# A change to a kernel

A Trainium2 kernel in raw Bass. Each change is traced through the code before it is run; then its result is given, and at the end why.

## The inputs

From the reference program:

~~~python
kernel_name = 'mk_vit_tower_d1_tok_img256_r4_ecae91'
~~~

The reference program's inputs, by name, type and shape:

~~~text
x: float32 [32, 64, 64, 1]
L0_tok_p_w: float32 [3, 32]
L0_tok_p_b: float32 [32]
L0_tok_fw1: float32 [4, 32, 32, 12, 12, 2]
L0_tok_fw2: float32 [4, 32, 32, 12, 12, 2]
L0_tok_w_w: float32 [4, 32, 32]
L0_tok_w_b: float32 [4, 32]
L0_tok_bn_g: float32 [4, 32]
L0_tok_bn_b: float32 [4, 32]
L0_tok_q_w: float32 [32, 1]
L0_tok_q_b: float32 [1]
L0_attn_W_qkv: float32 [192, 64]
L0_attn_b_qkv: float32 [192]
L0_attn_kln_w: float32 [16, 1, 4]
L0_attn_kln_b: float32 [16, 1, 4]
L0_attn_vln_w: float32 [16, 1, 4]
L0_attn_vln_b: float32 [16, 1, 4]
L0_attn_W_proj: float32 [64, 64]
L0_attn_b_proj: float32 [64]
L0_ffn_Wr: float32 [64, 64]
L0_ffn_br: float32 [64]
L0_ffn_W1: float32 [64, 64, 128]
L0_ffn_b1: float32 [64, 128]
L0_ffn_W2: float32 [64, 128, 64]
L0_ffn_b2: float32 [64, 64]
~~~

## The kernel

This version passes the check below. Parts that the changes do not touch are left out, as marked.

~~~python
import concourse.bass as bass
from concourse import mybir
from contextlib import ExitStack
import numpy as np
B, S, CH, LAYERS = 32, 64, 32, 4
QG, JN = 4, 8
KX, KY = 24, 12
KG = KX // QG
GM = KG * KY * 2
NPIX = S * S
CW = 512
NC = NPIX // CW
YF = KY * 2
XB = 4
EPS = 1e-5
# ... lines 16 to 21 left out
def constants():
# ... lines 23 to 35 left out
    use = np.array([1.0] * 16 + [0.0] * 8 + [1.0] * 8)[:, None] / S
# ... lines 37 to 64 left out
    mask = np.kron(np.eye(16), np.ones((4, 4))) / S
# ... lines 66 to 68 left out
    out = dict(tri=tri, pid=pid, fxs=fxs.reshape(128, 128), fyw=fyw.reshape(128, 64), txs=txs.reshape(128, 256), tyx=tyx.reshape(128, 128),
               ident=np.eye(128), avg=avg, grid=grid, mask=mask, iota=iota,
               f1=f1.reshape(128, 96), f2=f2.reshape(128, 24), gs=gs.reshape(12, GM), tyl=tyl.reshape(128, 128), txl=txl.reshape(128, 256))
    return {k: np.ascontiguousarray(v.astype(np.float32)) for k, v in out.items()}
def vit_tower(nc, x, lift_w, fw, w_w, scales, q_w, q_b, W_qkv, b_qkv, kln_w, kln_b, vln_w, vln_b,
              W_proj, b_proj, Wr, br, w_first, w_two, w_one, b2, c_tri, c_pid, c_fxs, c_fyw, c_txs, c_tyx, c_ident, c_avg, c_grid, c_mask, c_iota,
# ... lines 75 to 80 left out
    with ctx:
        def sb(name, shape, dt=fp32):
            return ctx.enter_context(nc.sbuf_tensor(name, shape, dt))
        def sem(name):
            return ctx.enter_context(nc.semaphore(name))
# ... lines 86 to 116 left out
        def tail(n, rows=128):
            pos[0] += n
            return flat[0:rows, pos[0] - n:pos[0]]
        TT = 16
        res = tail(1024)
        xn, xc, sq = tail(1024), tail(2048), tail(2048)
        red, red2, red3 = tail(512), tail(512), tail(512)
        kv = tail(2048)
        xt, rt = tail(2048, 65), tail(2048, 65)
        qt, kvm, ct = tail(2048, 64), tail(2048, 64), tail(2048, 64)
        gl, lg, comb = tail(1024), tail(1024), tail(1024)
        mx, ixf, gate = tail(128), tail(128), tail(64)
        acc = tail(1024)
        first, second, chosen = tail(1024), tail(1024), tail(512).bitcast(bf16)
        pos_ = xc[:, 0:1024]
        ntile, base = tail(64), tail(64)
# ... lines 133 to 138 stand in the diff
        yg = tail(1024).rearrange("p (s n) -> p s n", s=4)
        ysel = [gl, lg]
        assert pos[0] <= JN * NPIX
        wpos = [0]
# ... lines 143 to 149 stand in the diff
        w1_all = [pool_[:, 13312 + n * 128:13440 + n * 128] for n in range(EXPERTS // 2)]
        w2_all += [modes[:, 1024 + n * 65:1088 + n * 65] for n in range(SLOT_TILES - EXPERTS)]
        w1_all += [modes[:, 3104 + n * 128:3232 + n * 128] for n in range((SLOT_TILES - EXPERTS) // 2)]
        w12 = modes[:, 1024:3104].rearrange("p (n c) -> p n c", c=65)
        b1_first = modes[:, 5152:5216]
# ... lines 155 to 157 left out
        tri16 = tailw(64, 128).bitcast(bf16)
        wmean = tailw(32, 65)
# ... lines 160 to 180 left out
        banks = ctx.enter_context(nc.psum_tensor("banks", [128, 4096], fp32))
        pairs = [banks[:, n * 1024:(n + 1) * 1024] for n in range(4)]
        PA, PB, PC, PD = [[p[:, 0:512], p[:, 512:1024]] for p in pairs]
# ... lines 184 to 211 left out
        tail_in, ones_set, tail_chain = sem("tail_in"), sem("ones_set"), sem("tail_chain")
        pixels_sent, res_in = [sem("pixels_sent0"), sem("pixels_sent1")], sem("res_in")
        xn_ready, xt_full, xt_ready = sem("xn_ready"), sem("xt_full"), sem("xt_ready")
        var_ready, std_ready, sq_ready = sem("var_ready"), sem("std_ready"), sem("sq_ready")
        kv_full, q_full, qt_ready, kv_taken, kv_ready = (sem("kv_full"), sem("q_full"), sem("qt_ready"),
# ... lines 217 to 223 stand in the diff
        texf_ready, texr_full, texp_ready, slot_ready = (sem("texf_ready"), sem("texr_full"), sem("texp_ready"),
                                                         sem("slot_ready"))
        scattered, scattered_rest = sem("scattered"), sem("scattered_rest")
        first_sent, wd_in = sem("first_sent"), [sem(f"wd_in{s}") for s in range((SLOT_TILES - EXPERTS) // 4)]
        xg_in, yg_out = [sem(f"xg_in{s}") for s in range(XG)], [sem(f"yg_out{s}") for s in range(4)]
# ... lines 229 to 244 left out
        def _(sp):
# ... lines 246 to 253 left out
            sp.dma_start(liftr, lift_w[0:1, :].broadcast_to([24, CH])).then_inc(first_in, 16)
            sp.dma_start(ident[:, :], c_ident).then_inc(first_in, 16)
            sp.wait_ge(zeroed, 4)
            for g in range(QG):
                r = slice(g * CH, (g + 1) * CH)
# ... lines 259 to 265 left out
            def pixels(p, s):
# ... lines 267 to 273 left out
                for k in range(2):
                    for a in range(2):
                        for b in range(2):
                            c, r = s * 4 + k * 2 + b, (a * 2 + b) * 32
                            dst = pix[:, s, k * 512:(k + 1) * 512].rearrange("p (h n) -> p h n", h=2)
                            sp.dma_start(dst[r:r + 4], xv[2 * p + a, c]).then_inc(pix_in[s], 16)
                            if p == 0:
                                sp.dma_start(dst[r + 4:r + 7], gv[c]).then_inc(pix_in[s], 16)
            for i in range(4):
                load_weights(0, i)
            for q in range(QG):
                r = slice(q * CH, (q + 1) * CH)
# ... lines 286 to 291 left out
            for dst, src in ((fxs, c_fxs), (fyw, c_fyw), (txs, c_txs), (tyx, c_tyx), (avg, c_avg)):
                sp.dma_start(dst[:, :], src).then_inc(consts_in, 16)
            sp.dma_start(qb[:, :], q_b.rearrange("(a c) -> a c", a=1).broadcast_to([128, 1])).then_inc(consts_in, 16)
# ... lines 295 to 320 left out
            sp.wait_ge(v_full, 4)
            sp.dma_start(wlt, w_last).then_inc(low_in, 16)
            sp.dma_start(tyl, c_tyl).then_inc(low_in, 16)
            sp.wait_ge(v_full, 5)
            sp.dma_start(txl, c_txl).then_inc(low_in, 16)
# ... lines 326 to 332 stand in the diff
                sp.dma_start(lnwb[:, n * 64:(n + 1) * 64],
                             src.rearrange("h (a o) d -> a (h o d)", a=1).broadcast_to([128, 64])).then_inc(tail_in, 16)
            pv = pixels_out.rearrange("(q j) (h r n) -> r q j h n", q=QG, h=2, r=4)
            for j in range(JN):
                sp.wait_ge(b_free, B0 + LAYERS * BL - BF + j * 2 + 4)
                for r in range(4):
                    sp.dma_start(pv[r][:, j], proj[r * 32:r * 32 + QG, j, :, :]).then_inc(pixels_sent[j // 4], 16)
            for h in range(2):
                sp.wait_ge(pixels_sent[h], 256)
# ... lines 342 to 347 stand in the diff
            sp.dma_start(b1_first, w_first[:, 8192:8256]).then_inc(first_sent, 16)
            def tokens(g):
                src = slots_x[g * 512:(g + 1) * 512, :].rearrange("(k p) n -> p k n", k=4)
                sp.dma_start(xg[:, g % XG, :].rearrange("p (k n) -> p k n", k=4), src).then_inc(xg_in[g % XG], 16)
# ... lines 352 to 355 left out
            def further(n):
                r, e = slice((n % 2) * 64, (n % 2 + 1) * 64), bass.ds(es[n], 1)
# ... lines 358 to 378 left out
        def _(pool):
# ... lines 380 to 391 left out
            pool.memset(big[:, 0, 0:nz], 0.0).then_inc(zeroed, 1)
            pool.wait_ge(zeroed, 5)
            for h in range(2):
                pool.dma_start(slots_x[h * SLOT_TILES * 64:(h + 1) * SLOT_TILES * 64, :].rearrange("(p r) n -> p (r n)", p=128),
# ... lines 396 to 402 stand in the diff
                pool.memset(dst, value).then_inc(ones_set, 1)
# ... lines 404 to 409 stand in the diff
                                            None).then_inc(scattered if k * TT + t < NMOST else scattered_rest, 16)
            for g in range(GROUPS):
                pool.wait_ge(yg_ready, g + 1)
                pool.dma_start(slots_y[g * 512:(g + 1) * 512, :].rearrange("(k p) n -> p k n", k=4),
# ... lines 414 to 417 left out
            for part, count in enumerate(PARTS):
                for _ in range(count):
                    for k in range(2):
                        pool.indirect_dma_start(ysel[k][:, t * 64:(t + 1) * 64], None, slots_y,
                                                bass.IndirectOffsetOnAxis(ap=slot[:, k * TT + t:k * TT + t + 1],
# ... lines 423 to 425 left out
        def _(act):
# ... lines 427 to 429 left out
            def forward(l):
                for n in range(JN * 4):
                    v = big[:, n // 4, (n % 4) * 1024:(n % 4 + 1) * 1024]
                    act.activation(v, v, ACT.Relu, bias=bn[:, 9:10], scale=bn[:, 8:9]).then_inc(v_ready, 1)
            def negate(l):
                for i in range(STEPS):
                    act.wait_ge(w_in[i % 4], (2 * l + 1 + i // 4 if i % 4 < 2 else l + 1) * 16)
                    w = wslot[i % 4].rearrange("p (m r o) -> p m r o", m=24, r=2)[:, :, 0, :]
                    act.activation(w, w, ACT.Copy, scale=bn[:, 14:15]).then_inc(w_ready, 1)
            def inverse(l):
                def u_out(p, c, a):
                    full, free, P = ((c_full, c_free, PC), (d_full, d_free, PD))[a]
                    act.wait_ge(full, C0 + l * CL + p * NC + c + 1)
                    dst = big[:, 2 * p + a, :].rearrange("p (h k n) -> p k h n", h=2, k=NC)[:, c]
                    act.activation(dst, P[c % 2].rearrange("p (h n) -> p h n", h=2), ACT.Identity,
# ... lines 445 to 460 left out
            def negate_last(i):
# ... lines 462 to 466 left out
                act.activation(w, w, ACT.Copy, scale=bn[:, 14:15]).then_inc(w_ready, 1)
            def mixed_out(k):
                y = vlow[k].rearrange("p (b n) -> p b n", n=32)
                for v in range(2):
                    o = (k % 3) * 1024 + v * 512
                    act.wait_ge(v_taken, 2 * k + v + 1)
                    act.activation(y[:, :, v * 12:v * 12 + 12], banks[:, o:o + 384].rearrange("p (x b) -> p b x", b=B),
                                   ACT.Copy).then_inc(v_copied, 1)
# ... lines 475 to 485 left out
            for j in range(0, JN):
                for h in range(2):
                    act.wait_ge(v_free, j * NC + h * 4 + 8)
                    act.activation(proj[:, j, h, :], PB[h][:, :], ACT.Identity, bias=qbias[:, 0:1]).then_inc(b_free, 1)
            def deviation(n, scale, bias):
                act.wait_ge(var_ready, n)
                act.activation(red3[:, 0:bias], red2[:, 0:bias], ACT.Sqrt, scale=scale).then_inc(std_ready, 1)
            def xt_out(n):
                for b in range(4):
                    act.wait_ge(xt_full, n * 4 + b + 1)
                    act.activation(xt[0:64, b * 512:(b + 1) * 512], (PB + PC)[b][0:64, :], ACT.Copy).then_inc(xt_ready, 1)
# ... lines 497 to 518 stand in the diff
                act.wait_ge(xg_turned, g + 1)
                if g > 1:
                    act.wait_ge(hid_full, g - 1)
                act.activation(xgt[:, g % 2, :], PA[g % 2][:, 0:256], ACT.Copy).then_inc(xgt_ready, 1)
            def units(g):
# ... lines 524 to 526 left out
                for k in (0, 2):
                    done = act.activation(hid[:, g % 2, k * 128:(k + 1) * 128], (PB, PD)[g % 2][0][:, k * 64:k * 64 + 128],
# ... lines 529 to 542 left out
        def _(dve):
            for s, n in ((a_free, 2), (b_free, 2), (c_free, 2), (d_free, 2), (v_free, 4)):
                dve.sem_inc(s, n)
            def forward(l):
                a0, b0 = A0 + l * AL, B0 + l * BL
                last = l == LAYERS - 2
                def turn(j, i):
# ... lines 550 to 555 left out
                def rows_out(j):
# ... lines 557 to 567 left out
                    dve.sem_inc(dx_ready, 1)
                def spectra_out(j):
# ... lines 570 to 572 left out
                    src = P[:, :].rearrange("p (h n) -> p h n", h=2)[:, :, 0:384].rearrange("p h (m c) -> p m h c", c=16)
                    dst = spec.rearrange("p k x (j q) -> p j q k x", q=QG)[:, j]
                    if not last:
                        dst = spec.rearrange("p k x (j g s i) -> p j s g i k x", g=2, s=2, i=2)[:, j // 2, j % 2]
                    dve.transpose(dst, src).then_inc(free, 1)
                for j in range(JN + 2):
                    for i in range(4 if j < JN else 0):
                        turn(j, i)
# ... lines 581 to 584 left out
            def mixing(l):
                dve.tensor_copy(cur[:, :], params[:, l, :]).then_inc(cur_ready, 1)
                for n, base in ((1, 1024), (0, 2560)):
                    dve.wait_ge(m_full, 2 * l + 1)
                    P = banks[:, base:base + 1536]
                    src = bass.AP(P.tensor, P.offset, [P.ap[0], [1, 64], [512, 2], [64, 16]])
                    dve.transpose(ysp[:, n].rearrange("p r c b -> p (r c) b"), src).then_inc(m_free, 1)
                dve.wait_ge(m_full, 2 * l + 2)
                for h in range(2):
                    for r in range(2):
                        P = banks[:, r * 32 + h * 16:r * 32 + h * 16 + 1024]
                        src = bass.AP(P.tensor, P.offset, [P.ap[0], [1, 16], [512, 2], [64, 16]])
                        dve.transpose(ysp[:, 2, r, h * 16:(h + 1) * 16, :], src).then_inc(m_free, 1)
            def inverse(l):
                def turn(p, h):
# ... lines 600 to 603 left out
                    P = banks[:, 2048:4096] if p == 0 and h == 0 else banks[:, 0:2048]
                    src = P.rearrange("p (g k n) -> p n k g", g=QG, k=8)
                    dst = zt[:, p % 2].rearrange("p x (q c) -> p c q x", q=QG)[:, h * 16:(h + 1) * 16]
                    dve.transpose(dst, src).then_inc(z_free, 1)
                def take(p, c, a):
                    dve.wait_ge((c_free, d_free)[a], C0 + l * CL + p * NC + c + 3)
                    src = big[:, 2 * p + a, :].rearrange("p (h k n) -> p k h n", h=2, k=NC)[:, c]
                    dve.bn_stats(stats[:, (2 * p + a) * NC + c, :], src).then_inc(stat_done, 1)
                turn(0, 0)
                turn(0, 1)
                for p in range(JN // 2):
                    for c in range(NC):
                        take(p, c, 0)
                        take(p, c, 1)
                        if c in (2, 5) and p < JN // 2 - 1:
                            turn(p + 1, c // 3)
            def norm(l):
                n = [0]
                def step(ins):
                    n[0] += 1
                    ins.then_inc(bn_chain, 1)
                    dve.wait_ge(bn_chain, l * 5 + n[0])
                dve.wait_ge(stat_done, (l + 1) * JN * NC)
                dve.sem_inc(dve_past, 1)
                dve.bn_aggr(bn[:, 0:2], stats[:, :, :]).then_inc(bn_mm, 1)
                dve.wait_ge(bn_mm, l * 4 + 2)
                step(dve.tensor_tensor(bn[:, 3:4], bn[:, 0:1], PD[0][:, 0:1], ALU.subtract))
# ... lines 631 to 633 left out
                dve.tensor_scalar(bn[:, 4:5], PD[1][:, 1:2], EPS, None, ALU.add).then_inc(bn_sq, 1)
                dve.wait_ge(bn_sq, 2 * l + 2)
                step(dve.reciprocal(bn[:, 6:7], bn[:, 5:6]))
                step(dve.tensor_tensor(bn[:, 8:9], bn[:, 6:7], cur[:, 129:130], ALU.mult))
                step(dve.scalar_tensor_tensor(bn[:, 9:10], bn[:, 2:3], bn[:, 8:9], cur[:, 130:131], ALU.mult, ALU.add))
                dve.sem_inc(bn_done, 1)
            dve.wait_ge(first_in, NFIRST)
            dve.tensor_tensor(lsel.rearrange("p (m c) -> p m c", m=24), liftr.unsqueeze(1).to_broadcast([24, 24, CH]),
                              ident[0:24, 0:24].unsqueeze(2).to_broadcast([24, 24, CH]), ALU.mult).then_inc(lsel_ready, 1)
            for n, (P, full, free, k) in enumerate(((PA, a_full, a_free, 0), (PA, a_full, a_free, 1),
                                                    (PB, b_full, b_free, 0), (PB, b_full, b_free, 1))):
                dve.wait_ge(full, k + 1)
                dst = xk.rearrange("p (f n a) -> p f n a", f=2 * KX, n=B // 2)[:, :, n * 4:(n + 1) * 4, :]
                dve.tensor_copy(dst, P[k][0:64, 0:384].rearrange("p (n f a) -> p f n a", n=4, f=2 * KX)).then_inc(free, 1)
            dve.wait_ge(d_full, 1)
            dve.tensor_copy(gsum, PD[0][:, 0:GM]).then_inc(d_free, 1)
            for h in range(2):
                dve.wait_ge(c_full, h + 1)
                dve.tensor_copy(xsp[:, h * 384:(h + 1) * 384], PC[h][0:24, 0:384]).then_inc(c_free, 1)
            dve.wait_ge(d_free, 3)
            for k in range(6):
                full, free, P = ((a_full, a_free, pairs[0]), (b_full, b_free, pairs[1]))[k % 2]
                dve.wait_ge(full, 2 + k // 2 + 1)
                src = P[:, :].rearrange("p (h n) -> p h n", h=2)[:, :, 0:384].rearrange("p h (x b) -> p h x b", b=B)
                g = gsum[:, k * KX:(k + 1) * KX].rearrange("p (h x) -> p h x", h=2).unsqueeze(3).to_broadcast([128, 2, 12, B])
                dve.tensor_tensor(spec[:, k, 0:KX, :].rearrange("p (h x) b -> p h x b", h=2), src, g, ALU.add).then_inc(free, 1)
# ... lines 660 to 662 left out
            dve.sem_inc(lmix_ready, 1)
# ... lines 664 to 686 left out
            for g in range(QG):
                r = slice(g * 32, (g + 1) * 32)
# ... lines 689 to 706 left out
            def line_sums():
                dve.wait_ge(v_copied, 2)
                then(dve.tensor_tensor(y0, vlow[0][0:64].rearrange("p (b n) -> p n b", n=32)[:, 0:KX, :], first_x, ALU.subtract))
# ... lines 710 to 717 left out
            def second_moment(dst, stat, tmp):
                then(dve.bn_aggr(spare[:, 368 + tmp:370 + tmp], stat))
                then(dve.scalar_tensor_tensor(col[dst], col[tmp], col[tmp], col[tmp + 1], ALU.mult, ALU.add))
# ... lines 721 to 723 left out
            dve.tensor_tensor(gw.rearrange("p (g o) -> p g o", g=QG), PD[1][0:32, 64:192].rearrange("p (g o) -> p g o", g=QG),
                              cur[0:32, 0:32].unsqueeze(1).to_broadcast([32, QG, 32]), ALU.mult).then_inc(t1_taken, 1)
# ... lines 726 to 738 left out
            then(dve.tensor_scalar(bn[:, 3:4], bn[:, 3:4], EPS, None, ALU.add))
# ... lines 740 to 742 left out
            then(dve.tensor_tensor(col[7], col[7], col[6], ALU.subtract))
# ... lines 744 to 756 left out
            then(dve.reciprocal(bn[:, 6:7], bn[:, 5:6]))
# ... lines 758 to 761 left out
            then(dve.tensor_tensor(bn[:, 9:10], cur[:, 130:131], bn[:, 7:8], ALU.subtract))
# ... lines 763 to 766 left out
            dve.tensor_copy(shift, bn[:, 9:10].to_broadcast([128, 128])).then_inc(q_prep, 1)
            dve.sem_inc(bn_done, 1)
# ... lines 769 to 772 left out
            dve.transpose(turned_p[:, 1024:1536], PC[0]).then_inc(p1_turned, 1)
            dve.wait_ge(p1_turned, 2)
            for r in range(2):
                src = turned_p.rearrange("p (k j m) -> p j m k", k=6, m=32)[:, :, r:r + 3:2]
                dve.tensor_copy(xlow[:, :, r, :].rearrange("p j (h k) -> p j h k", h=2), src).then_inc(p1_ready, 1)
# ... lines 778 to 781 left out
            def step(ins):
                n[0] += 1
                ins.then_inc(tail_chain, 1)
                dve.wait_ge(tail_chain, n[0])
            def spread(a, k):
# ... lines 787 to 797 stand in the diff
                step(dve.tensor_tensor(c, grouped(src, 64), spread(red[:, 0:TT], 64), ALU.subtract))
                step(dve.tensor_tensor(w, c, c, ALU.mult))
                step(dve.tensor_reduce(red2[:, 0:TT], w, mybir.AxisListType.X, ALU.add))
# ... lines 801 to 808 stand in the diff
            step(dve.tensor_scalar(wmean, wmean, 0.25, None, ALU.mult))
            step(dve.tensor_tensor(w4, w4, spread(wmean, 4), ALU.subtract))
            dve.wait_ge(res_in, 128)
            dve.wait_ge(low_full, 1)
# ... lines 813 to 856 stand in the diff
                for t in range(b * 8, b * 8 + 8):
                    top = dve.max_index(ixs[:, t * 8:t * 8 + 8], mx[:, t * 8:t * 8 + 8], lg[:, t * 64:t * 64 + 64])
                step(top)
            step(dve.tensor_copy(ixf, ixs[:, :]))
            m8, i8 = grouped(mx, 8), grouped(ixf, 8)
            it = iota.unsqueeze(1).to_broadcast([128, TT, 64])
            f3, s3, c3 = grouped(first, 64), grouped(second, 64), grouped(comb, 64)
            step(dve.tensor_tensor(f3, it, i8[:, :, 0:1].to_broadcast([128, TT, 64]), ALU.is_equal))
            step(dve.tensor_tensor(s3, it, i8[:, :, 1:2].to_broadcast([128, TT, 64]), ALU.is_equal))
            step(dve.tensor_tensor(chosen, first, second, ALU.add))
            dve.sem_inc(chosen_ready, 1)
            step(dve.tensor_tensor(gate[:, 0:16], m8[:, :, 1], m8[:, :, 0], ALU.subtract))
            dve.sem_inc(dif_ready, 1)
            step(dve.tensor_scalar(ixf, ixf, 128.0, None, ALU.mult))
            e8 = grouped(ixf, 8)
            dve.wait_ge(ones_set, 5)
            dve.wait_ge(tot_full, 1)
            step(dve.tensor_scalar(base, PC[0][:, 0:64], 1.0 / 128, -0.50390625, ALU.mult, ALU.add))
            step(dve.tensor_scalar(base, base, 12582912.0, None, ALU.add))
            step(dve.tensor_scalar(ntile, base, -12582912.0, 0.0, ALU.add, ALU.max))
            step(dve.tensor_copy(run[0][:, 64:128], ntile))
            for k in range(6):
                a, b = run[k % 2], run[(k + 1) % 2]
                step(dve.tensor_tensor(b[:, 64:128], a[:, 64:128], a[:, 64 - 2 ** k:128 - 2 ** k], ALU.add))
            ends = run[0][:, 64:128]
            step(dve.tensor_tensor(base, ends, ntile, ALU.subtract))
            step(dve.tensor_tensor(base, base, iota, ALU.subtract))
            step(dve.tensor_scalar(base, base, 128.0, float((EXPERTS - 1) * 128), ALU.mult, ALU.add))
            dve.wait_ge(pos_full, 1)
            step(dve.scalar_tensor_tensor(grouped(sq[:, 0:1024], 64), grouped(pairs[1], 64), 128.0,
                                          base.unsqueeze(1).to_broadcast([128, TT, 64]), ALU.is_ge, ALU.mult))
            step(dve.tensor_tensor(pos_, pairs[1], sq[:, 0:1024], ALU.add))
            for n_, hot in enumerate((first, second)):
                step(dve.tensor_tensor(sq[:, 0:1024], pos_, hot, ALU.mult))
                s_ = slice(n_ * TT, (n_ + 1) * TT)
                step(dve.tensor_reduce(slotf[:, s_], grouped(sq[:, 0:1024], 64), mybir.AxisListType.X, ALU.add))
                step(dve.tensor_tensor(slotf[:, s_], slotf[:, s_], e8[:, :, n_], ALU.add))
                dve.tensor_copy(slot[:, s_], slotf[:, s_]).then_inc(slot_ready, 1)
            step(dve.tensor_scalar(sq[:, 0:64], ends, pid[:, 0:1], None, ALU.is_le))
            step(dve.tensor_reduce(texf, sq[:, 0:64], mybir.AxisListType.X, ALU.add))
            step(dve.tensor_scalar(texf, texf, float(EXPERTS - 1), None, ALU.min))
            dve.sem_inc(texf_ready, 1)
# ... lines 899 to 902 left out
            step(dve.reciprocal(gate[:, 48:64], gate[:, 32:48]))
            step(dve.tensor_tensor(gate[:, 32:48], gate[:, 16:32], gate[:, 48:64], ALU.mult))
            step(dve.tensor_tensor(f3, f3, spread(gate[:, 48:64], 64), ALU.mult))
            step(dve.tensor_tensor(s3, s3, spread(gate[:, 32:48], 64), ALU.mult))
            step(dve.tensor_tensor(comb, first, second, ALU.add))
            dve.sem_inc(comb_ready, 1)
            def units(g):
# ... lines 910 to 912 left out
                for k in (1, 3):
                    done = dve.tensor_scalar(hid[:, g % 2, k * 128:(k + 1) * 128], (PB, PD)[g % 2][1][:, k * 64 - 64:k * 64 + 64],
                                             b1_all[4 * g + k], 0.0, ALU.add, ALU.max)
                done.then_inc(odd_ready, 1)
            def outputs(g):
# ... lines 918 to 920 left out
                dve.tensor_copy(yg[:, g % 4, :], PC[g % 2][:, 0:256]).then_inc(yg_ready, 1)
# ... lines 922 to 929 left out
            for b in range(4):
                dve.wait_ge(ct_full, b + 1)
                dve.tensor_copy(ct[:, b * 512:(b + 1) * 512], (PB + PC)[b][0:64, :]).then_inc(ct_ready, 1)
            for b in range(2):
                dve.wait_ge(bias_full, b + 1)
                s_ = slice(b * 512, (b + 1) * 512)
                step(dve.tensor_tensor(acc[:, s_], PD[b][:, :], res[:, s_], ALU.add))
            t = 0
            for part, count in enumerate(PARTS):
                s_, t0 = slice(t * 64, (t + count) * 64), t
                dve.wait_ge(gathered[part], count * 32)
                for k, g0 in ((0, 48), (1, 32)):
                    y = grouped(ysel[k][:, s_], 64)
                    step(dve.tensor_tensor(y, y, spread(gate[:, g0 + t0:g0 + t0 + count], 64), ALU.mult))
                    step(dve.tensor_tensor(acc[:, s_], acc[:, s_], ysel[k][:, s_], ALU.add))
                dve.sem_inc(sum_ready, 1)
                t += count
        @block.tensor
        def _(pe):
            pe.wait_ge(images_in, 5 * 16)
            for n in range(B // 2):
                P, full = ((PA, a_full), (PB, b_full))[n // 8]
# ... lines 952 to 958 left out
            for h in range(2):
                for a in range(2):
                    o = a * KX * B + h * 384
                    mm = pe.matmul(PC[h][0:24, 0:384], f2[:, a, :], xk[:, o:o + 384], start=(a == 0), stop=(a == 1))
# ... lines 963 to 965 left out
            for k in range(6):
                full, free, P = ((a_full, a_free, PA), (b_full, b_free, PB))[k % 2]
# ... lines 968 to 976 left out
            def forward(l):
                fa, fb, fc, fd = A0 + l * AL, B0 + l * BL, C0 + l * CL + CI, D0 + l * CL + CI
                single = l == LAYERS - 2
                def gram_of(j):
                    for i in range(4):
                        pe.wait_ge(vt_ready, (l * JN + j) * 4 + i + 1)
                        for k in range(16):
                            o, m = (i % 2) * 1024 + k * 64, slice((k % 2) * 64, (k % 2 + 1) * 64)
# ... lines 985 to 989 left out
                def rows(j):
# ... lines 991 to 993 left out
                    for h in range(2):
                        for g in range(4):
                            src = vt[:, (2 * j + g % 2) % 3, :].rearrange("p (x h c) -> p h x c", x=32, h=2)
                            for q in range(QG):
                                r, m = slice(q * 32, (q + 1) * 32), slice(g * 32, (g + 1) * 32)
                                c = slice((g // 2) * 16, (g // 2 + 1) * 16)
                                last = pe.matmul((PA + PB)[q][m, :], fyw[r, h * 32:(h + 1) * 32], src[r, h, :, c],
# ... lines 1001 to 1004 left out
                def columns(j):
                    full, free, P, base = ((c_full, c_free, PC, fc), (d_full, d_free, PD, fd))[0 if single else j % 2]
                    pe.wait_ge(dx_ready, l * JN + j + 1)
                    pe.wait_ge(free, base + (j if single else j // 2) + 2)
                    for r in range(2):
                        for k in range(2):
                            for c in range(2):
                                m = slice(c * 64, (c + 1) * 64)
                                src = dx[m, :, :, r * 16 + k * 6:r * 16 + k * 6 + 6].rearrange("p q c f -> p q f c")
                                last = pe.matmul(P[c][k * 64:(k + 1) * 64, 0:384], fxs[m, r * 64:(r + 1) * 64], src,
# ... lines 1015 to 1055 left out
            def inverse(l, first):
                base = C0 + l * CL
                def spread(p, h):
                    if p > 0:
                        pe.wait_ge(z_free, l * JN + 2 * p + h)
                    out_banks = PC + PD if p == 0 and h == 0 else PA + PB
                    for t in range(2):
                        for r in range(2):
                            for a in range(2):
                                for g in range(QG):
                                    m, j = slice(g * 32, (g + 1) * 32), 2 * p + a
                                    o = out_banks[g][a * 64:(a + 1) * 64, t * 192:(t + 1) * 192]
                                    last = pe.matmul(o, txs[m, r * 128 + t * 64:r * 128 + t * 64 + 64],
                                                     ysp[m, :, r, h * 16:(h + 1) * 16, j * 4:j * 4 + 4], start=(r == 0), stop=(r == 1))
                    last.then_inc(z_full, 1)
                def conv(p, c):
                    pe.wait_ge(c_free, base + p * NC + c + 1)
                    pe.wait_ge(d_free, base + p * NC + c + 1)
                    for s in range(2):
                        for g in range(2):
                            r, m = slice(g * 64, (g + 1) * 64), slice(s * 64, (s + 1) * 64)
                            src = big[r, 2 * p + s, :].rearrange("p (h k n) -> p k h n", h=2, k=NC)[:, c]
                            pe.matmul((PC, PD)[g][c % 2][m, :], cur[r, r], src, start=True, stop=False)
                def lift(p, c):
                    pe.wait_ge(pix_in[c // 4], (p + 2) * 128)
                    b, o = c % 2, (c // 2 % 2) * 512
                    for a in range(2):
                        pe.wait_ge((c_free, d_free)[a], base + p * NC + c + 1)
                        r = slice((a * 2 + b) * 32, (a * 2 + b + 1) * 32)
                        pe.matmul((PC, PD)[a][b][:, :], lmix[r, :], pix[r, c // 4, o:o + 512], start=True, stop=False)
                def rows(p, c):
                    pe.wait_ge(z_free, l * JN + 2 * p + 2)
                    for k in range(4):
                        for a in range(2):
                            full, P = ((c_full, PC), (d_full, PD))[a]
                            m = slice(a * 64, (a + 1) * 64)
# ... lines 1092 to 1099 left out
                spread(0, 0)
                pe.wait_ge(m_free, 6 * l + 6)
                spread(0, 1)
                pe.wait_ge(z_free, l * JN + 1)
                for p in range(JN // 2):
                    for c in range(NC):
# ... lines 1106 to 1110 left out
                        if c in (2, 5) and p < JN // 2 - 1:
                            spread(p + 1, c // 3)
# ... lines 1113 to 1136 left out
            def mixed(k):
# ... lines 1138 to 1143 left out
                for t in range(2):
                    if t == 1:
                        pe.wait_ge(m_turn, k + 1)
                    for x_ in range(12):
                        for h in range(2):
                            r, v = slice(h * 64, (h + 1) * 64), (t + h) % 2
# ... lines 1150 to 1184 left out
            for k in range(6):
                for q in range(QG):
                    s_ = spec[:, k].rearrange("p x (j q) -> p q j x", q=QG)[:, q]
                    last = pe.matmul(low_part(k, q), minus_p, s_, start=False, stop=(k % 2 == 1))
            last.then_inc(p1_full, 1)
            pe.matmul(PD[0][:, 402:403], shift, qcol[:, 0:1], start=True, stop=True).then_inc(q_prep, 1)
            for j in range(JN):
                for c in range(NC):
# ... lines 1193 to 1195 left out
                    pe.matmul(PB[c // 4][r:r + 32, :], qscaled[:, :], big[:, j, c * CW:(c + 1) * CW], start=True,
                              stop=True).then_inc(v_free, 1)
            pe.wait_ge(p1_ready, 2)
            for j in range(JN):
                for r in range(2):
                    for q in range(QG):
                        m, o = slice(q * 32, (q + 1) * 32), (4 + q) * 512 + (j // 4) * 128
# ... lines 1203 to 1207 left out
            for h in range(2):
                for x2 in range(2):
                    for t in range(2):
                        for q in range(QG):
                            for i in range(4):
                                r, o = slice(i * 32, i * 32 + KY), i * 512 + h * 128 + x2 * 64
# ... lines 1214 to 1218 left out
            def keep_busy(n, bank):
                for _ in range(n):
                    pe.matmul(bank[:, 256:512], marks_bf[:, 0:128], marks_bf[:, 0:256], start=True, stop=True)
            def tokens_to_columns(src, banks_, full):
                for t in range(TT):
                    last = pe.transpose(banks_[t // 4][0:64, (t % 4) * 128:(t % 4 + 1) * 128], src[:, t * 64:(t + 1) * 64],
# ... lines 1225 to 1237 stand in the diff
                    last.then_inc(kv_full, 1)
            for b in range(4):
# ... lines 1240 to 1248 stand in the diff
                for j in range(h * 4, h * 4 + 4):
                    for x2 in range(2):
                        for q in range(QG):
                            r, o = slice(q * 32, (q + 1) * 32), (j * 2 + x2) * 128
                            last = pe.matmul((PA + PB)[q][0:64, j * 64:(j + 1) * 64], kv[r, o:o + 64],
                                             kv[r, o + 64:o + 128], start=(x2 == 0), stop=(x2 == 1))
# ... lines 1255 to 1270 stand in the diff
                last = pe.matmul(PA[t // 8][:, (t % 8) * 64:(t % 8 + 1) * 64], rt[:, t * 128:(t + 1) * 128], wproj[:, :],
# ... lines 1272 to 1284 stand in the diff
            keep_busy(64, PD[1])
            pe.wait_ge(chosen_ready, 1)
            pe.wait_ge(ones_set, 5)
            for t in range(TT):
                last = pe.matmul(PC[0][:, 0:64], ones_m[:, :], chosen[:, t * 64:(t + 1) * 64], start=(t == 0), stop=(t == TT - 1))
            last.then_inc(tot_full, 1)
            for b in range(2):
                pe.matmul(PB[b][:, :], tri16[:, :], chosen[:, b * 512:(b + 1) * 512], start=True, stop=False)
            for s in range(TT - 1):
                for b in range(2):
                    lo = max(s + 1, 8 * b)
                    n = 8 * b + 8 - lo
                    if n > 0:
                        earlier = chosen[:, s * 64:(s + 1) * 64].unsqueeze(1).to_broadcast([128, n, 64])
                        last = pe.matmul(PB[b][:, (lo - 8 * b) * 64:512], ones_m[:, :], earlier, start=False, stop=(s == 8 * b + 6))
            last.then_inc(pos_full, 1)
            pe.wait_ge(texf_ready, 1)
            pe.matmul(PD[0][0:1, 0:128], texf[:, 0:1], ident[:, :], start=True, stop=True).then_inc(texr_full, 1)
            def turn(g):
                if g > 1:
                    pe.wait_ge(xgt_ready, g - 1)
                    keep_busy(2, PA[g % 2])
                pe.wait_ge(xg_in[g % XG], g // XG * 16 + 16)
                for k in range(2):
                    last = pe.transpose(PA[g % 2][:, k * 128:(k + 1) * 128], xg[:, g % XG, k * 128:(k + 1) * 128], ident[:, :])
                last.then_inc(xg_turned, 1)
            def hidden(g):
# ... lines 1312 to 1317 left out
                for k in range(4):
                    r, o = slice((k % 2) * 64, (k % 2 + 1) * 64), slice(k // 2 * 128, (k // 2 + 1) * 128)
                    last = pe.matmul((PB, PD)[g % 2][k % 2][:, o], w1_all[2 * g + k // 2][r, :], xgt[r, g % 2, o], start=True,
                                     stop=True)
                last.then_inc(hid_full, 1)
            def outputs(g):
# ... lines 1324 to 1327 left out
                for k in range(4):
                    last = pe.matmul(PC[g % 2][:, k * 64:(k + 1) * 64], hid[:, g % 2, k * 128:(k + 1) * 128], w2_all[4 * g + k],
# ... lines 1330 to 1333 left out
            keep_busy(44, PA[0])
            pe.wait_ge(scattered_rest, (32 - NMOST) * 16)
            keep_busy(12, PA[0])
            turn(0)
            turn(1)
            hidden(0)
            for g in range(GROUPS):
                if g + 2 < GROUPS:
                    turn(g + 2)
# ... lines 1343 to 1347 left out
            tokens_to_columns(comb, PB + PC, ct_full)
            pe.wait_ge(ct_ready, 4)
            for t in range(TT):
# ... lines 1351 to 1420 left out
~~~

## The check

Each version is built for the chip and then run in the instruction-level simulator with its race detector on. The run must end, and the outputs must be finite and agree with the reference within bounds. A version can fail by a data race, a semaphore race, a deadlock, NaN or inf, wrong values, a read of memory that it has not written, or a refusal by the build. The simulator fills memory that was never written with NaN and refuses most reads of bytes that still belong to an earlier tile.

## Change 1, to the kernel above

~~~diff
--- before.py
+++ after.py
@@ -133,6 +133,7 @@
         run = [tail(128), tail(128)]
         slotf, texf = tail(32), tail(1)
         ones_m = tail(64).bitcast(bf16)
+        brb, wrc, mean64 = tail(64), tail(64, 64), tail(64, 64)
         xg = modes[:, 5632:7680].rearrange("p (s n) -> p s n", s=XG)
         xgt = tail(512).rearrange("p (s n) -> p s n", s=2)
         hid = tail(1024).rearrange("p (s n) -> p s n", s=2)
@@ -143,7 +144,7 @@
         def tailw(n, rows):
             wpos[0] += n
             return modes[0:rows, wpos[0] - n:wpos[0]]
-        wqkv, wproj, wroute = tailw(192, 65), tailw(64, 65), tailw(64, 65)
+        wqkv, wproj, wroute = tailw(192, 65), tailw(64, 65), tailw(64, 64)
         b2all, mask, iota, lnwb = tailw(64, 64), tailw(64, 64), tailw(64, 128), tailw(256, 128)
         tri, pid = tailw(128, 128), tailw(1, 128)
         w2_all = [pool_[:, 9216 + n * 64:9280 + n * 64] for n in range(EXPERTS)]
@@ -217,7 +218,9 @@
                                                          sem("kv_taken"), sem("kv_ready"))
         kvm_full, kvm_ready, att_full, rt_ready = sem("kvm_full"), sem("kvm_ready"), sem("att_full"), sem("rt_ready")
         proj_full, gelu_ready, lg_full = sem("proj_full"), sem("gelu_ready"), sem("lg_full")
-        lg_ready, pos_full = sem("lg_ready"), sem("pos_full")
+        pos_full = sem("pos_full")
+        res_ready, rstd_ready, xn2_ready = sem("res_ready"), sem("rstd_ready"), sem("xn2_ready")
+        mean_full, centred, br_in = sem("mean_full"), sem("centred"), sem("br_in")
         dif_ready, exp_ready, comb_ready = sem("dif_ready"), sem("exp_ready"), sem("comb_ready")
         ct_full, ct_ready, bias_full = sem("ct_full"), sem("ct_ready"), sem("bias_full")
         slots_zeroed, chosen_ready, tot_full = sem("slots_zeroed"), sem("chosen_ready"), sem("tot_full")
@@ -326,7 +329,7 @@
             sp.wait_ge(bn_done, LAYERS)
             for dst, src in ((wqkv[0:64, :], W_qkv), (wqkv[64:65, :], b_qkv.rearrange("(a n) -> a n", a=1)),
                              (wproj[0:64, :], W_proj), (wproj[64:65, :], b_proj.rearrange("(a n) -> a n", a=1)),
-                             (wroute[0:64, :], Wr), (wroute[64:65, :], br.rearrange("(a n) -> a n", a=1)),
+                             (wroute[0:64, :], Wr),
                              (b2all, b2), (mask, c_mask), (iota, c_iota), (tri, c_tri), (pid, c_pid)):
                 sp.dma_start(dst, src).then_inc(tail_in, 16)
             for n, src in enumerate((kln_w, vln_w, kln_b, vln_b)):
@@ -342,6 +345,7 @@
                 for q in range(QG):
                     sp.dma_start(res[q * 32:(q + 1) * 32, h * 512:(h + 1) * 512].rearrange("p (j n) -> p j n", j=4),
                                  pixels_out[q * JN + h * 4:q * JN + h * 4 + 4].rearrange("j (xp n) -> xp j n", xp=32)).then_inc(res_in, 16)
+            sp.dma_start(brb, br.rearrange("(a n) -> a n", a=1).broadcast_to([128, 64])).then_inc(br_in, 16)
             sp.wait_ge(low_full, 1)
             for n in range(4):
                 sp.dma_start(pool_[:, 9216 + n * 2048:11264 + n * 2048], w_first[:, n * 2048:(n + 1) * 2048]).then_inc(first_sent, 16)
@@ -396,7 +400,7 @@
                                big[:, 0, 0:nz]).then_inc(slots_zeroed, 16)
             for h in range(2):
                 pool.wait_ge(pixels_sent[h], 256)
-            fills = ((xt[64:65, :], 1.0), (rt[64:65, :], 1.0), (ones_m[:, :], 1.0), (run[0][:, 0:64], 0.0), (run[1][:, 0:64], 0.0))
+            fills = ((xt[64:65, :], 1.0), (rt[64:65, :], 1.0), (ones_m[:, :], 1.0), (run[0][:, 0:64], 0.0), (run[1][:, 0:64], 0.0), (mean64, 1.0 / 64))
             for n, (dst, value) in enumerate(fills):
                 if n:
                     pool.wait_ge(ones_set, n)
@@ -404,6 +408,7 @@
             pool.wait_ge(slots_zeroed, 32)
             for k in range(2):
                 pool.wait_ge(slot_ready, k + 1)
+                pool.wait_ge(xn2_ready, TT)
                 for t in range(TT):
                     pool.indirect_dma_start(slots_x, bass.IndirectOffsetOnAxis(ap=slot[:, k * TT + t:k * TT + t + 1], axis=0),
                                             xn[:, t * 64:(t + 1) * 64],
@@ -497,22 +502,23 @@
             deviation(1, 1.0, TT)
             xt_out(0)
             for b in range(4):
-                act.wait_ge(kv_taken, b + 1)
-                act.activation(sq[:, b * 512:(b + 1) * 512], xc[:, b * 512:(b + 1) * 512], ACT.Square).then_inc(sq_ready, 1)
+                act.wait_ge(kv_full, b + 1)
+                act.activation(sq[:, b * 512:(b + 1) * 512], (PA + PB)[b][:, :], ACT.Square).then_inc(sq_ready, 1)
+            deviation(2, 1.0 / 3, 512)
             for b in range(4):
                 act.wait_ge(q_full, b + 1)
                 act.activation(qt[:, b * 512:(b + 1) * 512], (PC + PD)[b][0:64, :], ACT.Copy).then_inc(qt_ready, 1)
-            deviation(2, 1.0 / 3, 512)
             act.preload_act_table(ACT.Gelu)
             for b in range(2):
                 act.wait_ge(proj_full, b + 1)
                 act.activation(gl[:, b * 512:(b + 1) * 512], PA[b][:, :], ACT.Gelu).then_inc(gelu_ready, 1)
             act.preload_act_table(ACT.Sqrt)
+            xt_out(1)
             deviation(3, 1.0, TT)
-            xt_out(1)
-            for b in range(2):
-                act.wait_ge(lg_full, b + 1)
-                act.activation(lg[:, b * 512:(b + 1) * 512], PA[b][:, :], ACT.Copy).then_inc(lg_ready, 1)
+            act.wait_ge(rstd_ready, 1)
+            for t in range(TT):
+                act.activation(xn[:, t * 64:(t + 1) * 64], xc[:, t * 64:(t + 1) * 64], ACT.Copy,
+                               scale=red3[:, t:t + 1]).then_inc(xn2_ready, 1)
             act.wait_ge(dif_ready, 1)
             act.activation(gate[:, 16:32], gate[:, 0:16], ACT.Exp).then_inc(exp_ready, 1)
             def turned(g):
@@ -787,11 +793,7 @@
                 return a.unsqueeze(2).to_broadcast([a.shape[0], a.shape[1], k])
             def grouped(a, k):
                 return a.rearrange("p (g k) -> p g k", k=k)
-            def over_deviation(dst, groups, k):
-                step(dve.reciprocal(red3[:, 0:groups], red3[:, 0:groups]))
-                step(dve.tensor_tensor(grouped(dst, k), grouped(xc[:, 0:groups * k], k), spread(red3[:, 0:groups], k),
-                                       ALU.mult))
-            def normalise(src, dst, turn):
+            def moments(src, turn):
                 c, w = grouped(xc[:, 0:1024], 64), grouped(sq[:, 0:1024], 64)
                 step(dve.tensor_reduce(red[:, 0:TT], grouped(src, 64), mybir.AxisListType.X, ALU.add))
                 step(dve.tensor_scalar(red[:, 0:TT], red[:, 0:TT], 1.0 / 64, None, ALU.mult))
@@ -801,8 +803,8 @@
                 step(dve.tensor_scalar(red2[:, 0:TT], red2[:, 0:TT], 1.0 / 64, EPS, ALU.mult, ALU.add))
                 dve.sem_inc(var_ready, 1)
                 dve.wait_ge(std_ready, turn)
-                over_deviation(dst, TT, 64)
-            dve.wait_ge(tail_in, 15 * 16)
+                step(dve.reciprocal(red3[:, 0:TT], red3[:, 0:TT]))
+            dve.wait_ge(tail_in, 14 * 16)
             step(dve.tensor_copy(tri16[:, :], tri[:, :]))
             w4 = grouped(wqkv[:, 64:192], 4)
             step(dve.tensor_reduce(wmean, w4, mybir.AxisListType.X, ALU.add))
@@ -813,44 +815,59 @@
             r4 = res.rearrange("p (h l n) -> p l h n", h=2, l=4)
             step(dve.tensor_tensor(r4, r4, banks[:, 0:2048].rearrange("p (l n) -> p l n", l=4)[:, :, 0:256]
                                    .rearrange("p l (h n) -> p l h n", h=2), ALU.add))
-            normalise(res, xn, 1)
+            moments(res, 1)
+            step(dve.tensor_tensor(grouped(xn, 64), grouped(xc[:, 0:1024], 64), spread(red3[:, 0:TT], 64), ALU.mult))
             dve.sem_inc(xn_ready, 1)
-            for b in range(4):
-                dve.wait_ge(kv_full, b + 1)
-                dve.tensor_copy(xc[:, b * 512:(b + 1) * 512], (PA + PB)[b][:, :]).then_inc(kv_taken, 1)
+            dve.wait_ge(mean_full, 1)
+            dve.tensor_tensor(wrc, wroute[0:64, :], PD[0][0:64, 0:64], ALU.subtract).then_inc(centred, 1)
+            def weighted(b):
+                w_ = lnwb[:, 0:128].unsqueeze(1).to_broadcast([128, 4, 128])
+                dve.tensor_tensor(grouped(xc[:, b * 512:(b + 1) * 512], 128), grouped((PA + PB)[b][:, :], 128), w_,
+                                  ALU.mult).then_inc(kv_taken, 1)
             for b in range(4):
                 dve.wait_ge(sq_ready, b + 1)
+                if b > 0:
+                    weighted(b - 1)
                 step(dve.tensor_reduce(red2[:, b * 128:(b + 1) * 128], grouped(sq[:, b * 512:(b + 1) * 512], 4),
                                        mybir.AxisListType.X, ALU.add))
             dve.sem_inc(var_ready, 1)
+            weighted(3)
+            dve.wait_ge(kv_taken, 4)
             dve.wait_ge(std_ready, 2)
-            step(dve.tensor_scalar(red3[:, 0:512], red3[:, 0:512], EPS, None, ALU.add))
             kv3 = kv.rearrange("p (t n) -> p t n", t=TT)
             for h in range(2):
                 s_, r = slice(h * 1024, (h + 1) * 1024), red3[:, h * 256:(h + 1) * 256]
+                step(dve.tensor_scalar(r, r, EPS, None, ALU.add))
                 step(dve.reciprocal(r, r))
                 step(dve.tensor_tensor(grouped(kv[:, s_], 4), grouped(xc[:, s_], 4), spread(r, 4), ALU.mult))
-                for n0_, op in ((0, ALU.mult), (1, ALU.add)):
-                    wb = lnwb[:, n0_ * 128:(n0_ + 1) * 128].unsqueeze(1).to_broadcast([128, TT // 2, 128])
-                    half = kv3[:, h * TT // 2:(h + 1) * TT // 2]
-                    step(dve.tensor_tensor(half, half, wb, op))
+                b_ = lnwb[:, 128:256].unsqueeze(1).to_broadcast([128, TT // 2, 128])
+                half = kv3[:, h * TT // 2:(h + 1) * TT // 2]
+                step(dve.tensor_tensor(half, half, b_, ALU.add))
                 dve.sem_inc(kv_ready, 1)
             for q in range(QG):
                 dve.wait_ge(kvm_full, q + 1)
-                step(dve.tensor_tensor(grouped(kvm[:, q * 512:(q + 1) * 512], 64), grouped((PA + PB)[q][0:64, :], 64),
-                                       mask.unsqueeze(1).to_broadcast([64, JN, 64]), ALU.mult))
-            dve.sem_inc(kvm_ready, 1)
+                dve.tensor_tensor(grouped(kvm[:, q * 512:(q + 1) * 512], 64), grouped((PA + PB)[q][0:64, :], 64),
+                                  mask.unsqueeze(1).to_broadcast([64, JN, 64]), ALU.mult).then_inc(kvm_ready, 1)
             for b in range(4):
                 dve.wait_ge(att_full, b + 1)
                 dve.tensor_tensor(rt[0:64, b * 512:(b + 1) * 512], (PC + PD)[b][0:64, :], xt[0:64, b * 512:(b + 1) * 512],
                                   ALU.add).then_inc(rt_ready, 1)
             step(dve.tensor_tensor(res, res, xn, ALU.add))
-            dve.wait_ge(gelu_ready, 2)
-            step(dve.tensor_tensor(res, res, gl, ALU.add))
-            normalise(res, xn, 3)
-            dve.sem_inc(xn_ready, 1)
             for b in range(2):
-                dve.wait_ge(lg_ready, b + 1)
+                dve.wait_ge(gelu_ready, b + 1)
+                s_ = slice(b * 512, (b + 1) * 512)
+                dve.tensor_tensor(res[:, s_], res[:, s_], gl[:, s_], ALU.add).then_inc(res_ready, 1)
+            dve.wait_ge(res_ready, 2)
+            moments(res, 3)
+            dve.sem_inc(rstd_ready, 1)
+            dve.wait_ge(br_in, 16)
+            for b in range(2):
+                dve.wait_ge(lg_full, b + 1)
+                s_ = slice(b * 512, (b + 1) * 512)
+                step(dve.tensor_tensor(grouped(lg[:, s_], 64), grouped(PA[b][:, :], 64), spread(red3[:, b * 8:b * 8 + 8], 64),
+                                       ALU.mult))
+                step(dve.tensor_tensor(grouped(lg[:, s_], 64), grouped(lg[:, s_], 64),
+                                       brb.unsqueeze(1).to_broadcast([128, 8, 64]), ALU.add))
                 for t in range(b * 8, b * 8 + 8):
                     top = dve.max(mx[:, t * 8:t * 8 + 8], lg[:, t * 64:t * 64 + 64])
                 step(top)
@@ -1225,13 +1242,15 @@
                                         ident[:, :])
                     if t % 4 == 3:
                         last.then_inc(full, 1)
-            keep_busy(48, PD[1])
+            keep_busy(84, PD[1])
+            pe.wait_ge(tail_in, 14 * 16)
+            pe.wait_ge(ones_set, 6)
+            pe.matmul(PD[0][0:64, 0:64], mean64, wroute[0:64, :], start=True, stop=True).then_inc(mean_full, 1)
             pe.wait_ge(xn_ready, 1)
             tokens_to_columns(xn, PB + PC, xt_full)
-            pe.wait_ge(tail_in, 15 * 16)
-            pe.wait_ge(ones_set, 2)
-            pe.wait_ge(xt_ready, 4)
             for t in range(TT):
+                if t % 4 == 0:
+                    pe.wait_ge(xt_ready, (t // 4) + 1 if t < 8 else 4)
                 last = pe.matmul((PA + PB)[t // 4][:, (t % 4) * 128:(t % 4 + 1) * 128], xt[:, t * 128:(t + 1) * 128],
                                  wqkv[:, 64:192], start=True, stop=True)
                 if t % 4 == 3:
@@ -1240,9 +1259,7 @@
                 pe.matmul((PC + PD)[b][0:64, :], wqkv[:, 0:64], xt[:, b * 512:(b + 1) * 512], start=True,
                           stop=True).then_inc(q_full, 1)
             pe.wait_ge(kv_taken, 1)
-            keep_busy(24, PA[0])
-            pe.wait_ge(sq_ready, 4)
-            keep_busy(40, PA[0])
+            keep_busy(64, PA[0])
             pe.wait_ge(kv_taken, 4)
             for h in range(2):
                 pe.wait_ge(kv_ready, h + 1)
@@ -1255,16 +1272,15 @@
                             if j == JN - 1 and x2 == 1:
                                 last.then_inc(kvm_full, 1)
             pe.wait_ge(qt_ready, 4)
-            keep_busy(16, PD[1])
-            pe.wait_ge(kvm_ready, 1)
-            for j in range(JN):
-                for q in range(QG):
+            for q in range(QG):
+                pe.wait_ge(kvm_ready, q + 1)
+                for j in range(JN):
                     qv = qt[:, j * 256:(j + 1) * 256].rearrange("p (x n) -> p x n", x=2)[:, :, q * 32:(q + 1) * 32]
                     o = (PC + PD)[j // 2][0:64, (j % 2) * 256:(j % 2 + 1) * 256]
                     last = pe.matmul(o.rearrange("p (x n) -> p x n", x=2)[:, :, q * 32:(q + 1) * 32],
                                      kvm[:, q * 512 + j * 64:q * 512 + (j + 1) * 64], qv, start=True, stop=True)
-                if j % 2 == 1:
-                    last.then_inc(att_full, 1)
+                    if q == QG - 1 and j % 2 == 1:
+                        last.then_inc(att_full, 1)
             for t in range(TT):
                 if t % 4 == 0:
                     pe.wait_ge(rt_ready, t // 4 + 1)
@@ -1272,13 +1288,13 @@
                                  start=True, stop=True)
                 if t % 8 == 7:
                     last.then_inc(proj_full, 1)
-            pe.wait_ge(gelu_ready, 2)
-            keep_busy(60, PD[1])
-            pe.wait_ge(xn_ready, 2)
-            tokens_to_columns(xn, PB + PC, xt_full)
-            pe.wait_ge(xt_ready, 8)
+            pe.wait_ge(res_ready, 2)
+            tokens_to_columns(res, PB + PC, xt_full)
+            pe.wait_ge(centred, 1)
             for t in range(TT):
-                last = pe.matmul(PA[t // 8][:, (t % 8) * 64:(t % 8 + 1) * 64], xt[:, t * 128:(t + 1) * 128], wroute[:, :],
+                if t % 4 == 0:
+                    pe.wait_ge(xt_ready, 4 + t // 4 + 1)
+                last = pe.matmul(PA[t // 8][:, (t % 8) * 64:(t % 8 + 1) * 64], xt[0:64, t * 128:(t + 1) * 128], wrc,
                                  start=True, stop=True)
                 if t % 8 == 7:
                     last.then_inc(lg_full, 1)
~~~

### Trace

1. The hunks, in order.
- Tail allocation: `brb` (64 columns), `wrc` and `mean64` (64 columns, 64 rows) are added.
- `wroute` shrinks to 64 rows.
- Semaphores: `lg_ready` goes. `res_ready`, `rstd_ready`, `xn2_ready`, `mean_full`, `centred` and `br_in` come.
- SP: the `br` row load leaves `tail_in`. `brb` is loaded on `br_in` after the `res` loads.
- Pool: a sixth fill writes `mean64`. The scatter waits for `xn2_ready` at TT.
- ACT: squares now come from PSUM `(PA + PB)[b]`, `deviation(2)` moves up, `xt_out(1)` moves before `deviation(3)`, the logit copy goes, and 16 scaled copies `xc` to `xn` come.
- DVE: `normalise` becomes `moments`. `wrc` is computed from `PD[0]`. `weighted(b)` replaces the kv copy, `kvm_ready` counts to 4, and logits are scaled and biased from `PA[b]`.
- PE: a mean matmul into `PD[0][0:64, 0:64]`, finer waits on `xt_ready`, attention with `q` outermost, transposes of `res`, and logits through `wrc`.

2. Does the tail still fit? The printed tails sum as follows: 7680 through `red3`, 9728 with `kv`, 13824 with `xt, rt`, 19968 with `qt, kvm, ct`, 23040 with `comb`, and 23360 with `gate`. Then come 24384 with `acc`, 26944 with `chosen`, 27425 with `ones_m`, 27617 with the new three, and 30177 after `xgt`, `hid` and `yg`. The bound is 8 * 4096 = 32768. A starting offset and a few lines are left out, but the growth is only 192 columns.

3. Are the load counts right? The list has 2 + 2 + 1 + 5 = 10 loads, and the four norm rows make 14. Both waiters use `14 * 16`. `brb` has its own semaphore, reaches 16, and DVE waits `br_in, 16`. It lies in `big`, and its load follows `sp.wait_ge(pixels_sent[h], 256)`, which follows all the `b_free` waits, as the `res` loads do.

4. Is `mean64` written before its use? The fills are chained by `ones_set`, and the last one raises it to 6. PE waits `pe.wait_ge(ones_set, 6)`. The product is (1/64) times the column sums of `wroute`, replicated over 64 rows. `wrc` is then the centred weight. Since x · (W − column mean) equals (x − mean) · W, logits times `red3` plus `brb` give the old value.

5. Who reads and rewrites `PD[0]` around the mean matmul? PE writes it and raises `mean_full`. DVE reads it:
`dve.tensor_tensor(wrc, wroute[0:64, :], PD[0][0:64, 0:64], ALU.subtract).then_inc(centred, 1)`.
This stands after `dve.sem_inc(xn_ready, 1)`. The next PE writer of the bank is the q loop, `pe.matmul((PC + PD)[b][0:64, :], wqkv[:, 0:64], ...)`. With b = 2 that is `PD[0][0:64, :]`, the same 64 rows and the same columns 0 to 63.

6. Is there a path from the DVE read to that PE write? PE waits, between the mean matmul and q trip 2, for `xn_ready` 1, then for `xt_ready` 1, 2, 4 and 4.
- `xn_ready` is raised before the DVE read, so it does not cover it.
- `xt_ready` comes from ACT in `xt_out(0)`, which waits only for `xt_full`, raised by PE transposes. ACT's earlier `deviation(1)` waits for `var_ready` 1, which is also before the read.
- `centred` is waited for only before the router matmuls, much later.
- `kv_taken`, raised after the DVE read, is waited for only after the q loop.
No wait orders the two. The read and the write touch the same bytes, and the same bank and quadrants. The Trainium skill's page on PSUM says a TensorE write and a VectorE read on one bank and quadrant at once raise a collision, and asks for a semaphore guard. DVE normally reads while PE is still transposing, but that is timing and not an order. This is a data race.

7. Are the kv squares and `weighted` sound? ACT reads bank b after `kv_full` b+1. DVE waits `sq_ready` b+1 and then runs `weighted(b - 1)`. Trip 1 waits for 2 and reads bank 0, and the final `weighted(3)` follows `sq_ready` 4. DVE therefore reads each bank after ACT has left it. PE's `keep_busy(64, PA[0])` follows `kv_taken` 1, so both reads of `PA[0]` are over. The kvm matmuls follow `kv_taken` 4. `dve.wait_ge(kv_taken, 4)` covers the same-engine read of `xc`.

8. Does the attention loop keep its results? Each matmul has `start=True, stop=True` and its own columns, so clearing bits in the bank loses no data. `kvm_ready` rises to 4, one per q, and `att_full` rises at q = 3 for j = 1, 3, 5, 7, which is 4. `rt_ready` counts stay as they were.

9. Does the second norm deadlock? DVE raises `res_ready` to 2, PE transposes `res`, and ACT copies `xt` on `xt_full` 5 to 8 before `deviation(3)`. DVE waits for `std_ready` 3 with `var_ready` already 3. PE needs nothing from DVE there beyond `centred`. The chain proceeds. `xt_ready` 5 to 8 matches `4 + t // 4 + 1`.

10. Who touches `xc` after `moments(res, 3)`? ACT reads it in 16 activations after `rstd_ready`, each raising `xn2_ready`. DVE goes on and later writes it: `pos_ = xc[:, 0:1024]`, with `step(dve.tensor_tensor(pos_, pairs[1], sq[:, 0:1024], ALU.add))`. DVE's waits in between are `br_in`, `lg_full`, `ones_set`, `tot_full` and `pos_full`. The PE side of these waits on `xt_ready` 8, which ACT raised before these copies, and on `chosen_ready` from DVE. Only Pool waits for `xn2_ready`, after `slot_ready`, which follows the `pos_` write. No printed wait orders ACT's reads before DVE's write. In the old code DVE did both itself. This is a second data race.

11. Are the other new accesses covered? ACT's write of `xn` follows `rstd_ready`, which follows DVE's `res + xn`. The scatter's read of `xn` follows `xn2_ready` 16. The scale `red3[:, t:t + 1]` was written by a chained reciprocal before `rstd_ready`. `ACT.Copy` with a pointer scale is a legal operand form.

12. Counts, space, algebra and progress hold. Two unordered pairs remain on every schedule: `PD[0]` read by DVE and rewritten by the q matmul at b = 2, and later `xc` read by ACT and overwritten as `pos_`. The first is met earlier. Values would probably be right by timing, so the forecast is that the race detector stops the version at a data race, with the `PD[0]` pair first.

Verdict before the run: it fails with a data race (chance of passing: 6 in 100).

### Result

The version failed with a data race.

~~~text
PsumBankConflict: PSUM bank conflict (core 0): PE WRITE(banks) and the earlier DVE READ(banks) both use PSUM bank 6, partitions 0-31, and nothing orders them: the earlier instruction is DVE instruction #544 and engine PE is only synchronized with DVE instructions through #543.
Prior Instruction I-3333 : DVE TensorTensor wait:S[mean_full]>=1 out=[dt.float32@big_set+27489:[[32768, 64], [1, 64]]] in=[dt.float32@pool_set+256:[[18432, 64], [1, 64]], dt.float32@banks_set+3072:[[4096, 64], [1, 64]]] op=AluOpType.subtract  update:S[centred]++1
Current Instruction I-9363 :  PE Matmult out=[dt.float32@banks_set+3072:[[4096, 64], [1, 512]]] in=[dt.float32@big_set+10752:[[32768, 65], [1, 512]], dt.float32@pool_set:[[18432, 65], [1, 64]]] start_tensor_calc=True stop_tensor_calc=True tile_size=(128, 64) tile_position=(0, 0)  update:S[q_full]++1
~~~

## Trying a fix

Step 6 found this pair: DVE #544 is the `wrc` subtract, reading bank 6 and raising `centred`; PE I-9363 is the q matmul at b = 2, synchronized only through #543. PE needs `centred` before that loop. Step 10's `xc` pair needs `xn2_ready` before the `pos_` write.

~~~diff
--- before.py
+++ after.py
@@ -903,4 +903,5 @@
             step(dve.scalar_tensor_tensor(grouped(sq[:, 0:1024], 64), grouped(pairs[1], 64), 128.0,
                                           base.unsqueeze(1).to_broadcast([128, TT, 64]), ALU.is_ge, ALU.mult))
+            dve.wait_ge(xn2_ready, TT)
             step(dve.tensor_tensor(pos_, pairs[1], sq[:, 0:1024], ALU.add))
             for n_, hot in enumerate((first, second)):
@@ -1256,4 +1257,5 @@
                 if t % 4 == 3:
                     last.then_inc(kv_full, 1)
+            pe.wait_ge(centred, 1)
             for b in range(4):
                 pe.matmul((PC + PD)[b][0:64, :], wqkv[:, 0:64], xt[:, b * 512:(b + 1) * 512], start=True,
~~~

`centred` 1 puts DVE's bank 6 read before the q loop. DVE needs only `mean_full` there, so no cycle forms. `xn2_ready` at TT counts all 16 ACT reads before `pos_` is written; ACT needs only `rstd_ready`, raised earlier, for those copies. No count or space changes. The remaining risk is a later race hidden by the first stop, perhaps in a left-out line, or a router choice altered by rounding; the printed handoffs look ordered. Chance of passing: 85 in 100.

The patched version passed the check.

The run confirms that the two waits suffice for the check; it was not run on a chip. Both are real orders, and together they cure the faults. No run tested the `xn2_ready` hunk alone. "PE needs `centred` before that loop" is wider than the need: only trip b = 2 writes `PD[0]`, so the wait could stand just before it. The patch gives up q trips 0 and 1 overlapping the `wrc` read. The later `centred` wait is now redundant.

## Why change 1 failed

The deciding rule is the one in the Trainium skill's page on PSUM: guard by bank and quadrant. That page says a TensorE write meeting a VectorE read there raises `PSUM_COLLISION` and spoils the read, so a chip is exposed whenever the two overlap. A late read would instead take q values. How often timing allows either was not run.

Before the change no mean product was read from `PD[0]` here, and DVE itself both read `xc` for the normalised tokens and overwrote it.

The trace in hindsight. Step 6 decided it, after step 5 had found the bank, the rows and the trip b = 2. The tail sum in step 2 is confirmed: 27425 + 64 = 27489, the printed offset of `wrc`, so the starting offset left open there is 0. The second race, in step 10, never appeared in a message, since the run stopped earlier. The code supports it, and the patched version orders it with `dve.wait_ge(xn2_ready, TT)`, but no run shows what happens without that line. The remark in step 6 that DVE normally reads during the transposes, and the one in step 12 that values would probably be right by timing, are guesses, not run.

To carry over. When a change puts a small extra result in a PSUM bank that a later matmul reuses, find the wait, direct or through other instructions, that puts the read's completion before that matmul; a semaphore raised just before the read does not cover it. When a read moves to another engine, look for the next writer of that buffer as well.
